# A change to a kernel

A Trainium2 kernel in raw Bass. Each change is traced through the code before it is run; then its result is given, and at the end why.

## The inputs

From the reference program:

~~~python
kernel_name = 'mk_sandwich_d2_jaxref_r8_311a29'
~~~

The reference program's inputs, by name, type and shape:

~~~text
L0_attn_x: float32 [1, 1024, 512]
L0_attn_Wq: float32 [512, 512]
L0_attn_Wkv: float32 [512, 256]
L0_attn_Wo: float32 [512, 512]
L0_attn_bo: float32 [512]
L0_ffn_gate_t: int32 [1792, 512]
L0_ffn_up_t: int32 [1792, 512]
L0_ffn_down_t: int32 [512, 1792]
L0_ffn_gate_s: float32 [1792]
L0_ffn_up_s: float32 [1792]
L0_ffn_down_s: float32 [512]
L1_ffn_gate_w: float32 [1376, 512]
L1_ffn_up_w: float32 [1376, 512]
L1_ffn_down_w: float32 [512, 1376]
L1_ffn_gate_a: float32 [16, 512]
L1_ffn_gate_b: float32 [1376, 16]
L1_ffn_up_a: float32 [16, 512]
L1_ffn_up_b: float32 [1376, 16]
L1_ffn_down_a: float32 [16, 1376]
L1_ffn_down_b: float32 [512, 16]
~~~

## The kernel

This version passes the check below. Parts that the changes do not touch are left out, as marked.

~~~python
from contextlib import ExitStack
import concourse.bass as bass
from concourse import mybir
P = 128
T, D = 1024, 512
NT, ND = T // P, D // P
H, G, HD = 32, 8, 16
REP = H // G
TERMS = ((0, 0), (0, 1), (1, 0), (1, 1), (0, 2), (2, 0))
QROWS = HD * len(TERMS)
MROWS = 3
RING = 3
LEAD = 5
UNITS = REP * (NT // 2) * 3
NEG = -1.0e30
LN_EPS = 1.0e-5
FF0, FF1, RANK = 1792, 1376, 16
N0, N1 = FF0 // P, -(-FF1 // P)
TAIL = FF1 - (N1 - 1) * P
FF1P = N1 * P
# ... lines 21 to 24 left out
CH, SUB = T // 2, 4
# ... lines 26 to 28 left out
def row_tile(pos):
    return NT - 1 - (pos - LEAD) % NT
def unit(pos, h, c):
    before = sum(REP * len(chunks(row_tile(i))) for i in range(pos))
    return before + len(chunks(row_tile(pos))) * h + c
def chunks(qt):
    if qt < NT // 2:
        return [(0, (qt + 1) * P, True)]
    return [(0, D, False), (D, (qt + 1) * P, True)]
class Chain:
    def __init__(self, engine, sem, base=0):
        self.engine, self.sem, self.n = engine, sem, base
# ... lines 41 to 48 left out
def build(nc, x_in, Wq, Wkv, Wo, bo, gate_t, up_t, down_t, gate_s, up_s, down_s,
          gate_w, up_w, down_w, gate_a, gate_b, up_a, up_b, down_a, down_b, dft, power, inverse, out):
    with ExitStack() as ctx:
        def sb(name, shape, dt=F32):
            return ctx.enter_context(nc.sbuf_tensor(name, shape, dt))
        def sem(name):
            return ctx.enter_context(nc.semaphore(name))
        def dram(name, shape, dt=F32):
            return nc.dram_tensor(name, shape, dt, kind="Internal").ap()
        ARENA = 200
        arena = sb("arena", [P, ARENA * 256])
        def room(kib, shape, dt=F32):
            n = 1
            for k in shape:
                n *= k
            words = -(-n * (4 if dt in (F32, I32) else 2) // 4)
            start = int(kib * 256)
            assert start + words <= ARENA * 256
            v = arena[:, start:start + words]
            v = v if dt == F32 else v.bitcast(dt)
            names = "abcd"[:len(shape)]
            if len(shape) > 1:
                v = v.rearrange("p (" + " ".join(names) + ") -> p " + " ".join(names),
                                **{names[i]: shape[i] for i in range(len(shape))})
            return v
# ... lines 74 to 79 left out
        probs = room(80, [2, REP, T])
        qt6 = room(112, [RING, REP, T], BF16)
        kt6 = room(136, [G, T], BF16)
        ctxt = room(152, [ND, T])
        wo = room(168, [ND, D])
        osb = room(176, [T])
        recb = room(180, [T])
        ctxn = room(184, [T])
        vall = room(188, [NT, G, HD])
        junk = room(192, [REP, D], BF16)
# ... lines 90 to 92 left out
        wkv = room(88, [ND, 2 * G * HD])
# ... lines 94 to 99 left out
        prep_dw = [room(16, [FF1]), room(21.5, [FF1])]
        prep_dp = [room(27, [FF1]), room(174.5, [FF1])]
        prep_dn = [room(152, [2, FF1P], F16), room(157.5, [2, FF1P], F16)]
        prep_de = room(163, [FF1])
        prep_pw = room(168.5, [FF1])
# ... lines 105 to 107 left out
        w1d = room(37, [2, N1, D], F16)
        spec = room(59, [2, ND, CH])
        sq = room(75, [2, CH])
        w1g = room(80, [2, ND, FF1], F16)
        w1u = room(101.5, [2, ND, FF1], F16)
# ... lines 113 to 125 left out
        mx = sb("mx", [P, REP, NT])
        mx2 = sb("mx2", [P, REP, NT // 2])
        mr = sb("mr", [P, REP, NT])
# ... lines 129 to 132 left out
        ident = sb("ident", [P, P])
# ... lines 134 to 138 left out
        qp_d = dram("qp_d", [3, H * HD, T], BF16)
        kp_d = dram("kp_d", [3, G * HD, T], BF16)
        mt_d = dram("mt_d", [G, P, P], BF16)
        den_d = dram("den_d", [G, REP, T])
        rec_d = dram("rec_d", [G, REP, T])
        ps = ctx.enter_context(nc.psum_tensor("ps", [P, 8, 512], F32))
        s_bank = lambda u: ps[:, u % 2, :]
        st_bank = lambda n: ps[:, 2 + 2 * (n % 2):4 + 2 * (n % 2), :]
        o_bank = ps[:, 6:8, :]
        o_flat = o_bank.rearrange("p b n -> p (b n)")
        x_loaded, wkv_loaded, wq_loaded, wo_loaded = [sem("x_loaded0"), sem("x_loaded1")], sem("wkv_loaded"), sem("wq_loaded"), sem("wo_loaded")
        ident_ready, ident_zero = sem("ident_ready"), sem("ident_zero")
        strip_ready = sem("strip_ready")
        dve_passed, pool_passed, sp_passed = sem("dve_passed"), sem("pool_passed"), sem("sp_passed")
        dve_chain, pool_chain = sem("dve_chain"), sem("pool_chain")
        xn_ready, xnt_psum, xnt_ready = sem("xn_ready"), sem("xnt_psum"), sem("xnt_ready")
        wk_ready = sem("wk_ready")
        proj_psum, v_psum, v_ready = sem("proj_psum"), sem("v_psum"), sem("v_ready")
        piece0, proj_free, pieces_ready, pieces_stored = sem("piece0"), sem("proj_free"), sem("pieces_ready"), [sem("pieces_stored0"), sem("pieces_stored1")]
        res_ready, piece1 = sem("res_ready"), sem("piece1")
        kt_loaded, qt_loaded, ones_ready = sem("kt_loaded"), sem("qt_loaded"), sem("ones_ready")
        s_ready, s_taken = sem("s_ready"), sem("s_taken")
        m3_ready, mt_ready, mt_stored, m_loaded = sem("m3_ready"), sem("mt_ready"), sem("mt_stored"), sem("m_loaded")
# ... lines 162 to 168 stand in the diff
            link(nc.vector.tensor_scalar(r.bitcast(I32), v.bitcast(I32), -0.5, float(0x5F3759DF), ALU.mult, ALU.add))
            for _ in range(3):
                link(nc.vector.tensor_tensor(nw[:, 0, 0:n], v, r, ALU.mult))
                link(nc.vector.tensor_tensor(nw[:, 1, 0:n], nw[:, 0, 0:n], r, ALU.mult))
                link(nc.vector.tensor_scalar(nw[:, 2, 0:n], nw[:, 1, 0:n], -0.5, 1.5, ALU.mult, ALU.add))
                link(nc.vector.tensor_tensor(r, r, nw[:, 2, 0:n], ALU.mult))
        XS, WS, TS = 2.0 ** 10, 2.0 ** 8, 2.0 ** 10
        EXPONENT = 0x7F800000
        y_ready, y_free = sem("y_ready"), sem("y_free")
        tr_done = [sem(f"tr_done{j}") for j in range(8)]
        nat_ready = sem("nat_ready")
        rows_loaded = sem("rows_loaded")
# ... lines 181 to 187 stand in the diff
        prep_stored = [sem("prep_stored0"), sem("prep_stored1")]
        exps_ready, pw_stored, pw_loaded = sem("exps_ready"), sem("pw_stored"), sem("pw_loaded")
        prep_chain = sem("prep_chain")
        pd_loaded, pd_done, pd_stored = [sem("pd_loaded0"), sem("pd_loaded1")], sem("pd_done"), [sem("pd_stored0"), sem("pd_stored1")]
        drow_stored, drow_loaded = sem("drow_stored"), sem("drow_loaded")
        w1_loaded = [sem(f"w1_loaded{i}") for i in range(3)]
        tables_loaded = sem("tables_loaded")
        gu_ready, gu_free, sg_ready, hs_ready, hi_ready, hid_ready, down_done = (
            sem("gu_ready"), sem("gu_free"), sem("sg_ready"), sem("hs_ready"), sem("hi_ready"), sem("hid_ready"), sem("down_done"))
        f_ready, f_taken, sq_ready, sqh_ready, sqp_ready, c_ready = (
            sem("f_ready"), sem("f_taken"), sem("sq_ready"), sem("sqh_ready"), sem("sqp_ready"), sem("c_ready"))
        top_ready, e_ready = sem("top_ready"), sem("e_ready")
        wf_ready, wf_taken, prod_ready, prodh_ready, prodp_ready = (
# ... lines 201 to 204 left out
        lora_d = dram("lora_d", [2, FF1, D])
        lorad_d = dram("lorad_d", [D, FF1])
        w1n_d = dram("w1n_d", [4, FF1, D], F16)
        w1dn_d = dram("w1dn_d", [2, D, FF1P], F16)
        pw_d = dram("pw_d", [FF1P])
        drow_d = dram("drow_d", [D])
        row_b = sb("row_b", [P, D], F32)
        sc0 = sb("sc0", [P, 4, N0])
        ex0 = sb("ex0", [P, 4, N0])
        e1 = sb("e1", [P, 2, N1])
        ie1 = sb("ie1", [P, 2, 1])
        gs1 = sb("gs1", [P, N1])
        r1 = sb("r1", [P, N1])
        pw1 = sb("pw1", [P, N1])
        f1 = sb("f1", [P, ND])
        top = sb("top", [P, 8])
        ntop = sb("ntop", [P, 2])
        etop = sb("etop", [P, 8])
# ... lines 223 to 241 stand in the diff
                sp.dma_start(lora_nat[m][0:TAIL, N1 - 1, :], b[full:FF1, :]).then_inc(lora_in, 16)
# ... lines 243 to 248 stand in the diff
        def transposes(sp, use, dst):
            for i in range(SUB):
                sp.wait_ge(nat_ready, SUB * use + i + 1)
                for piece in range(2):
                    sp.dma_start_transpose(dst(piece)[:, :, i * P:(i + 1) * P], nat[:, piece, i, :]).then_inc(tr_done[use], 16)
        def prep_load(sp, ht, b, h):
            for m, w in enumerate((gate_w, up_w)):
                sp.dma_start(prep_w[0:h, b, m, :], w[bass.ds(ht * P, h), :]).then_inc(prep_loaded[b], 16)
            sp.dma_start(prep_p[0:h, b, :, :], lora_d[:, bass.ds(ht * P, h), :].rearrange("m p d -> p m d")).then_inc(prep_loaded[b], 16)
        def prep_store(sp, ht, b, h):
            sp.wait_ge(prep_done, 2 * (ht + 1))
            sp.dma_start(w1n_d[:, bass.ds(ht * P, h), :].rearrange("i p d -> p i d"), prep_n[0:h, b, :, :]).then_inc(prep_stored[b], 16)
        def down_load(sp, o):
            sp.dma_start(prep_dw[o % 2], down_w[o * P:(o + 1) * P, :]).then_inc(pd_loaded[o % 2], 16)
            sp.dma_start(prep_dp[o % 2], lorad_d[o * P:(o + 1) * P, :]).then_inc(pd_loaded[o % 2], 16)
        def sp_rest(sp):
            sp.wait_ge(lora_stored[0], 16 * 19)
            sp.wait_ge(lora_stored[1], 16 * 19)
# ... lines 267 to 270 left out
            sp.wait_ge(y_free, 4 * 2)
            sp.dma_start(row_b[:, :], down_s.rearrange("(a d) -> a d", a=1).broadcast_to([P, D])).then_inc(rows_loaded, 16)
            with sp.Fori(0, (N1 - 3) // 2) as pair:
# ... lines 274 to 276 left out
            prep_store(sp, N1 - 3, 0, P)
            prep_load(sp, N1 - 1, 0, TAIL)
            prep_store(sp, N1 - 2, 1, P)
            prep_store(sp, N1 - 1, 0, TAIL)
# ... lines 281 to 285 left out
            sp.dma_start(prep_pw[:, :], pw_d[0:FF1].rearrange("(a n) -> a n", a=1).broadcast_to([P, FF1])).then_inc(pw_loaded, 16)
# ... lines 287 to 299 left out
            sp.wait_ge(prep_stored[0], 16 * (N1 // 2 + 1))
            sp.wait_ge(prep_stored[1], 16 * (N1 // 2))
            for m, w in enumerate((w1g, w1u)):
# ... lines 303 to 308 left out
            sp.wait_ge(y_free, 4 * 4)
# ... lines 310 to 321 left out
        def norm_add(dve, link, q, k, c, take, use):
            for i in range(SUB):
                dve.wait_ge(y_ready, SUB * q + i + 1)
                take(i).then_inc(y_free, 1)
            dve.wait_ge(y_free, SUB * k + SUB)
# ... lines 327 to 382 left out
        def prepare_hidden(dve, link):
            link(nc.vector.memset(e1[:, :, :], 1.0))
            def tile(ht, b, h, use):
                chain = Chain(dve, prep_chain, PREP_LINKS * ht)
                w, p, e = prep_w[0:h, b, :, :], prep_p[0:h, b, :, :], e1[0:h, :, bass.ds(ht, 1)]
                dve.wait_ge(prep_loaded[b], 48 * (use + 1))
                chain(nc.vector.tensor_tensor(p, p, w, ALU.add))
                chain(nc.vector.tensor_reduce(e, p, mybir.AxisListType.X, ALU.max, apply_absolute_value=True))
                exponent(chain, e, e, 2.0 ** -60)
                inverse_of(chain, ie1[0:h, :, :], e, 8)
                if not isinstance(use, int) or use > 0:
                    dve.wait_ge(prep_stored[b], 16 * use)
                for m in range(2):
                    chain.later(nc.vector.tensor_scalar(prep_n[0:h, b, 2 * m, :], p[:, m, :], ie1[0:h, m, :], None, ALU.mult))
                chain.settle()
# ... lines 398 to 402 left out
            with dve.Fori(1, (N1 - 1) // 2) as pair:
                for b in range(2):
                    tile(2 * pair + b, b, P, pair)
            tile(N1 - 1, 0, TAIL, (N1 - 1) // 2)
            dve.wait_ge(prep_done, 2 * N1)
# ... lines 408 to 412 left out
        PREP_LINKS = 7
        def prepare_down(dve, link):
            for b in range(2):
                link(nc.vector.memset(prep_dn[b][:, :, FF1:FF1P], 0.0))
            dve.wait_ge(pw_loaded, 16)
            for o in range(ND):
# ... lines 419 to 423 left out
                scaled_pieces(dve, link, prep_de[:, :], f1[:, o:o + 1], ie1[:, 0, :], dn[:, 0, 0:FF1], dn[:, 1, 0:FF1], pd_done,
# ... lines 425 to 427 left out
        def scaled_pieces(dve, link, v, e, ie, high, low, done, stored):
# ... lines 429 to 431 left out
            if stored:
                dve.wait_ge(*stored)
            link(nc.vector.tensor_scalar(high, v, ie, None, ALU.mult))
            nc.vector.scalar_tensor_tensor(out=low, in0=v, scalar=ie, in1=high, op0=ALU.mult, op1=ALU.subtract).then_inc(done, 1)
        def top_lags(dve, link, c):
            for i in range(SUB):
# ... lines 438 to 440 left out
                p = ps[:, 4 + i, :]
                link(nc.vector.tensor_scalar(cr[:, 0:LAGS], p[:, 0:LAGS], 2.0 ** -14, None, ALU.mult))
                nc.vector.tensor_scalar(cr[:, LAGS:D], p[:, D - LAGS:0:-1], 2.0 ** -14, None, ALU.mult).then_inc(y_free, 1)
                dve.wait_ge(y_free, SUB * (4 + c) + i + 1)
# ... lines 445 to 481 left out
        def dve_rest(dve):
# ... lines 483 to 485 left out
            def add_bias(i):
                return nc.vector.tensor_tensor(y[:, i, :], ps[:, 4 + i, :], row_b[:, :], ALU.add)
            def by_row_scale(i):
                return nc.vector.tensor_tensor(y[:, i, :], ps[:, 4 + i, :], row_b[:, :], ALU.mult)
# ... lines 490 to 498 left out
                top_lags(dve, link, c)
            dve.wait_ge(e_ready, 2 * SUB)
            link(nc.vector.reciprocal(rsum[:, :], wsum[:, :]))
            link(nc.vector.tensor_scalar(rsum[:, :], rsum[:, :], 2.0 ** -22, None, ALU.mult))
            link(nc.vector.memset(notdc[:, :], 1.0))
            link(nc.vector.memset(notdc[0:1, :], 0.0))
            for c in range(2):
                spectra(dve, link, c)
            for c in range(2):
                norm_add(dve, link, 4 + c, 6 + c, c,
                         lambda i: nc.vector.tensor_scalar(y[:, i, :], ps[:, 4 + i, :], rsum[:, SUB * c + i:SUB * c + i + 1],
                                                           None, ALU.mult), 6 + c)
# ... lines 511 to 523 stand in the diff
                    continue
                s = stores % 2
                if stores >= 2:
                    act.wait_ge(lora_stored[s], 16 * (stores // 2))
                h, w = (height(0, b), D) if kind == "p" else (P, FF1 // 4)
                nc.scalar.copy(lora_out[0:h, s, 0:w], bank[0:h, 0:w]).then_inc(lora_taken, 1)
                act.wait_ge(lora_taken, k + 1)
                dst = (lora_d[a, b * P:b * P + h, :] if kind == "p"
# ... lines 532 to 537 stand in the diff
            for c in range(2):
                for ft in range(ND):
                    act.wait_ge(f_ready, 4 * c + ft + 1)
                    nc.scalar.activation(spec[:, c, ft, :], ps[:, ft, :], ACT.Copy, scale=1.0 / (XS * TS)).then_inc(f_taken, 1)
                    k = 4 * c + ft
                    if k >= 2:
                        act.wait_ge(sqp_ready, k - 1)
                    nc.scalar.activation(sq[:, k % 2, :], ps[:, ft, :], ACT.Square, scale=1.0 / (4 * XS * TS)).then_inc(sq_ready, 1)
                    if k >= 4:
                        act.wait_ge(c_ready, 4)
                    act.wait_ge(sq_ready, k + 1)
                    nc.scalar.copy(sqp[:, 0, ft, :], sq[:, k % 2, :]).then_inc(sqh_ready, 1)
                for i in range(SUB):
                    k = SUB * c + i
                    act.wait_ge(top_ready, k + 1)
                    nc.scalar.activation(etop[:, 0:TOPK], top[:, 0:TOPK], ACT.Exp, bias=ntop[:, 0:1],
                                         accum_out=wsum[:, k:k + 1]).then_inc(chain, 1)
                    n += 1
                    act.wait_ge(chain, n)
# ... lines 557 to 559 left out
            for c in range(2):
                for ft in range(ND):
# ... lines 562 to 564 left out
                    nc.scalar.activation(wspec[:, ft, :], ps[:, ft, :], ACT.Copy, scale=16.0 / (TS * TS)).then_inc(wf_taken, 1)
                for k in range(4):
                    act.wait_ge(prod_ready, 4 * c + k + 1)
                    if c:
                        act.wait_ge(y_ready, 4 * SUB + SUB)
                    ft = (k // 2) + 2 * (k % 2)
                    nc.scalar.copy(sqp[:, 0, ft, :], prod[:, k % 2, :]).then_inc(prodh_ready, 1)
            for c in range(2):
                act_ffn(act, 2 * N0 + N1 * c, N1, lambda ht: gs1[:, ht], lambda ht: r1[:, ht], TAIL, 2 + c, 6 + c)
        def act_ffn(act, base, tiles, gate_scale, up_scale, tail, before, q):
            def tile(ht, h, first):
# ... lines 576 to 581 left out
                nc.scalar.activation(sg[0:h, b, :], ps[0:h, 2 * b, :], ACT.Silu, scale=gsc[0:h, :]).then_inc(sg_ready, 1)
                nc.scalar.activation(u_sb[0:h, b, :], ps[0:h, 2 * b + 1, :], ACT.Copy, scale=usc[0:h, :]).then_inc(gu_free, 1)
            def high(ht, h, first):
# ... lines 585 to 588 left out
                elif before:
                    act.wait_ge(y_ready, SUB * q)
# ... lines 591 to 602 left out
        def pool_rest(pool):
# ... lines 604 to 615 left out
            for c in range(2):
                pool_ffn(pool, 2 * N0 + N1 * c, N1, TAIL)
        def pool_ffn(pool, base, tiles, tail):
# ... lines 619 to 627 left out
                n = base + ht
                pool.wait_ge(hi_ready, n + 1)
                nc.gpsimd.tensor_tensor(hid[0:h, 1, n % 2, :], hs[0:h, n % 2, :], hid[0:h, 0, n % 2, :], ALU.subtract).then_inc(hid_ready, 1)
            product(0, P, True)
            product(1, P, True)
            low(0, P, True)
            product(2, P, False)
            low(1, P, True)
            with pool.Fori(3, tiles - 1) as ht:
                product(ht, P, False)
                low(ht - 1, P, False)
            product(tiles - 1, tail, False)
            low(tiles - 2, P, False)
# ... lines 641 to 683 stand in the diff
            for c in range(2):
                pe.wait_ge(tr_done[c], 16 * 2 * SUB)
                pe_ffn(pe, N0 * c, N0, P, c, 2 + c, lambda p: w0g, lambda p: w0u, lambda p: w0d, TWO, ((0, 0), (1, 0)))
            pe.wait_ge(tables_loaded, 48)
            pe.wait_ge(gu_free, 2 * N0)
            pe.wait_ge(sg_ready, 2 * N0)
            for c in range(2):
                pe.wait_ge(tr_done[2 + c], 16 * 2 * SUB)
                for ft in range(ND):
                    if c:
                        pe.wait_ge(sq_ready, ft + 1)
                    product(pe, ps[:, ft, :], lambda w, kt: dft_sb[:, w, kt, ft * P:(ft + 1) * P],
                            lambda r, kt: xt[:, c, r, kt, :], f_ready)
                pe.wait_ge(sqp_ready, 4 * (c + 1))
                for i in range(SUB):
                    pe.wait_ge(y_free, SUB * (3 + c) + i + 1)
                    product(pe, ps[:, 4 + i, 0:LAGS], lambda w, kt: sqp[:, w, kt, i * P:(i + 1) * P],
                            lambda r, kt: pow_sb[:, r, kt, :], c_ready)
            for c in range(2):
                pe.wait_ge(tr_done[4 + c], 16 * 2 * SUB)
                pe.wait_ge(sq_ready, 8)
                for ft in range(ND):
                    if c:
                        pe.wait_ge(wf_taken, ft + 1)
                    product(pe, ps[:, ft, :], lambda w, kt: dft_sb[:, w, kt, ft * P:(ft + 1) * P],
                            lambda r, kt: wt[:, r, kt, :], wf_ready)
                pe.wait_ge(prodp_ready, 4 * (c + 1))
                for i in range(SUB):
                    pe.wait_ge(y_free, SUB * (5 + c) + i + 1)
                    product(pe, ps[:, 4 + i, :], lambda w, kt: sqp[:, w, kt, i * P:(i + 1) * P],
                            lambda r, kt: inv_sb[:, r, kt, :], y_ready)
# ... lines 715 to 718 left out
            for c in range(2):
                pe.wait_ge(tr_done[6 + c], 16 * 2 * SUB)
                pe_ffn(pe, 2 * N0 + N1 * c, N1, TAIL, c, 8 + c, lambda p: w1g[:, p], lambda p: w1u[:, p], lambda p: w1d[:, p],
                       THREE, ((0, 0), (1, 0), (0, 1)))
        def product(pe, to, lhs, rhs, ready):
            for kt in range(ND):
                for w, r in THREE:
                    last = nc.tensor.matmul(to, lhs(w, kt), rhs(r, kt), start=(kt, w, r) == (0, 0, 0),
                                            stop=(kt, w, r) == (ND - 1, 1, 0))
            last.then_inc(ready, 1)
        def pe_ffn(pe, base, tiles, tail, c, k, gate, up, down, terms, down_terms):
            def hidden(ht, h, first):
# ... lines 731 to 734 left out
                for o, w in ((0, gate), (1, up)):
                    for kt in range(ND):
                        for t in terms:
                            last = nc.tensor.matmul(ps[0:h, 2 * (n % 2) + o, :], w(t[0])[:, kt, bass.ds(ht * P, h)],
                                                    xt[:, c, t[1], kt, :], start=(kt, t) == (0, terms[0]),
                                                    stop=(kt, t) == (ND - 1, terms[-1]))
                last.then_inc(gu_ready, 1)
            def out_of(ht, h, first, last_tile):
                n = base + ht
                pe.wait_ge(hid_ready, n + 1)
                for i in range(SUB):
                    if first:
                        pe.wait_ge(y_free, SUB * (k - 1) + i + 1)
                    for t in down_terms:
                        last = nc.tensor.matmul(ps[:, 4 + i, :], hid[0:h, t[0], n % 2, i * P:(i + 1) * P], down(t[1])[0:h, ht, :],
                                                start=first and t == down_terms[0], stop=last_tile and t == down_terms[-1])
                    if last_tile:
                        last.then_inc(y_ready, 1)
                if not last_tile:
                    last.then_inc(down_done, 1)
# ... lines 755 to 766 left out
        def for_groups(eng, body):
            body(eng, 0, 0)
            with eng.Fori(1, G - 2) as g:
                body(eng, g, 1)
            body(eng, G - 2, G - 2)
            body(eng, G - 1, G - 1)
        PATHS = "ddmdmdm"
        RECIPROCAL_STEP, NORM_STEP, OUT_STEP = 2, 4, (0, 1)
        def load_q(sp, g):
            for s, (qp, _) in enumerate(TERMS):
                src = qp_d[qp].rearrange("(g h d) t -> g d h t", g=G, h=REP)
                sp.dma_start(qt6[HD * s:HD * (s + 1), g % RING, :, :], src[g]).then_inc(qt_loaded, 16)
        def maxima_path(sp, g):
# ... lines 780 to 787 left out
            sp.dma_start(qt6[QROWS:QROWS + MROWS, g % RING, :, :],
                         mt_d[g, 0:MROWS * REP * NT, :].rearrange("(i r) q -> i (r q)", i=MROWS)
                         .rearrange("i (h t) -> i h t", h=REP)).then_inc(m_loaded, 16)
            yield
        def den_path(sp, g):
            sp.wait_ge(o_taken, g + 1)
            sp.dma_start(den_d[g], osb[HD:P:32, :]).then_inc(den_stored, 16)
            yield
            sp.wait_ge(den_stored, 16 * (g + 1))
            sp.dma_start(dens[:, :], den_d[g].rearrange("h (a b) -> (h a) b", b=32)).then_inc(den_loaded, 16)
            yield
            sp.wait_ge(rec_ready, g + 1)
            sp.dma_start(rec_d[g].rearrange("h (a b) -> (h a) b", b=32), recs[:, :]).then_inc(rec_stored, 16)
            yield
            sp.wait_ge(rec_stored, 16 * (g + 1))
# ... lines 803 to 813 stand in the diff
                    sp.wait_ge(st_ready, 32 * g)
                else:
                    sp.wait_ge(qt_loaded, 2 * 16 * len(TERMS))
                load_q(sp, g + 2)
            m = maxima_path(sp, g + 1) if shape < G - 1 else iter(())
            d = den_path(sp, g - 1) if shape > 0 else iter(())
            for path in PATHS:
                next(m if path == "m" else d, None)
# ... lines 822 to 827 stand in the diff
            if not isinstance(g, int) or g > 0:
                pool.wait_ge(ctx_stored, 16 * REP * g)
            nc.gpsimd.tensor_tensor(ctxn[:, :], osb[:, :], recb[:, :], ALU.mult).then_inc(ctx_ready, 1)
        def pool_group(pool, g, shape):
            for kt in range(NT):
                pool.wait_ge(p_ready, 32 * g + 4 * kt + 4)
                diag = probs[:, kt % 2, :, kt * P:(kt + 1) * P]
                pool.sem_inc(pool_passed)
                nc.gpsimd.affine_select(out=diag, in_=diag, compare_op=ALU.is_ge, fill=0.0, base=0,
                                        pattern=[[0, REP], [1, P]], channel_multiplier=-1).then_inc(masked, 1)
                if kt == 0:
                    if shape > 0:
                        pool.wait_ge(pv_done, NT * g)
                    nc.gpsimd.tensor_copy(vcur[:, :, 0:HD], vall[:, :, g, :]).then_inc(vcur_ready, 1)
                if kt == NORM_STEP and shape > 0:
                    normalise(pool, g - 1)
        def row_max(dve, g, pos, first):
            qt = row_tile(pos)
            for h in range(REP):
                for c, (k0, k1, diagonal) in enumerate(chunks(qt)):
                    u = unit(pos, h, c)
                    dve.wait_ge(s_ready, UNITS * g + u + 1)
                    w = k1 - k0
                    if diagonal:
                        to = mx[:, h, qt:qt + 1] if c == 0 else mx2[:, h, qt - NT // 2:qt - NT // 2 + 1]
                        if pos > 0:
                            dve.wait_ge(s_taken, UNITS * g + unit(pos - 1, h, len(chunks(row_tile(pos - 1))) - 1) + 1)
                        elif not first:
                            dve.wait_ge(s_taken, UNITS * (g - 1) + unit(NT - 1, h, len(chunks(row_tile(NT - 1))) - 1) + 1)
# ... lines 857 to 863 left out
        def max_pieces(dve, g):
# ... lines 865 to 868 left out
            p3 = m3[:, 0:MROWS * REP * NT].rearrange("p (i h t) -> p i h t", i=MROWS, h=REP)
# ... lines 870 to 878 left out
        def ahead(g, kt, shape):
            n = NT + kt + LEAD
            if shape + n // NT >= G:
# ... lines 882 to 888 left out
        def dve_group(dve, g, shape):
            for kt in range(NT):
                to = ahead(g, kt, shape)
# ... lines 892 to 895 left out
                if kt == RECIPROCAL_STEP and shape > 0:
                    reciprocals(dve, g - 1)
        def take_o(act, g):
            act.wait_ge(pv_done, NT * (g + 1))
            if not isinstance(g, int) or g > 0:
                act.wait_ge(ctx_ready, g)
            nc.scalar.copy(osb[:, :], o_flat).then_inc(o_taken, 1)
        def act_group(act, g, shape):
            for kt in range(NT):
                for h in range(REP):
                    n = 32 * g + 4 * kt + h
                    act.wait_ge(st_ready, n + 1)
                    if h == 0 and (kt >= 2 or shape > 0):
                        act.wait_ge(pv_done, NT * g + kt - 1)
                    nc.scalar.activation(probs[:, kt % 2, h, kt * P:T],
                                         st_bank(h).rearrange("p b n -> p (b n)")[:, kt * P:T],
                                         ACT.Exp, scale=HD ** -0.5).then_inc(p_ready, 1)
                    if (kt, h) == OUT_STEP and shape > 0:
                        take_o(act, g - 1)
        def scores(pe, g, pos, h, c, first):
            qt = row_tile(pos)
            u = unit(pos, h, c)
            k0, k1, _ = chunks(qt)[c]
            if u == 0:
                pe.wait_ge(qt_loaded, 16 * len(TERMS) * (g + 1))
            if not first or u >= 2:
                pe.wait_ge(s_taken, UNITS * g + u - 1)
            nc.tensor.matmul(s_bank(u)[:, 0:k1 - k0], qt6[0:QROWS, g % RING, h, qt * P:(qt + 1) * P],
                             kt6[0:QROWS, g, k0:k1], start=True, stop=True).then_inc(s_ready, 1)
        def scores_t(pe, g, kt, h, b, shape):
            n = 4 * kt + h
            if b == kt // 4 and (shape > 0 or n >= 2):
                pe.wait_ge(p_ready, 32 * g + n - 1)
            q0, q1 = max(kt * P, b * 512), (b + 1) * 512
            last = nc.tensor.matmul(st_bank(h)[:, b, q0 - b * 512:512], kt6[0:QROWS + MROWS, g, kt * P:(kt + 1) * P],
                                    qt6[0:QROWS + MROWS, g % RING, h, q0:q1], start=True, stop=True)
            if b == 1:
                last.then_inc(st_ready, 1)
        def row_ranges(kt):
            return [(max(q, kt * P), q + 2 * P) for q in range(T - 2 * P, kt * P - 2 * P, -2 * P)]
        def weighted(pe, g, kt, i, shape):
            q0, q1 = row_ranges(kt)[i]
            b, last_range = q0 // 512, i == len(row_ranges(kt)) - 1
            if i == 0:
                pe.wait_ge(p_ready, 32 * g + 4 * kt + 4)
                if kt == 0:
                    pe.wait_ge(vcur_ready, g + 1)
                    if shape > 0:
                        pe.wait_ge(o_taken, g)
            if last_range:
                pe.wait_ge(masked, NT * g + kt + 1)
            for h in range(REP):
                last = nc.tensor.matmul(o_bank[32 * h:32 * h + 32, b, q0 - b * 512:q1 - b * 512], vcur[:, kt, :],
                                        probs[:, kt % 2, h, q0:q1], start=kt == 0 and q1 % 512 == 0, stop=(kt + 1) * P == (b + 1) * 512,
                                        tile_position=(0, 32 * h))
            if last_range:
                last.then_inc(pv_done, 1)
        def pe_group(pe, g, shape):
            pe.wait_ge(m_loaded, 16 * (g + 1))
            for kt in range(NT):
                to = ahead(g, kt, shape)
                halves = 2 if kt < NT // 2 else 1
                for slot in range(REP * halves):
                    h, half = divmod(slot, halves)
                    if to:
                        scores(pe, *to, h, half, False)
                    scores_t(pe, g, kt, h, half if halves == 2 else 1, shape)
                    if slot in SUM_SLOTS[kt]:
                        i = SUM_SLOTS[kt].index(slot)
                        if kt > 0:
                            weighted(pe, g, kt - 1, i, shape)
                        elif shape > 0:
                            weighted(pe, g - 1, NT - 1, i, 1)
        SUM_SLOTS = ((2,), (3, 4, 6, 7), (3, 4, 6, 7), (3, 5, 7), (1, 2, 3), (2, 3), (2, 3), (2,))
        @block.sync
        def _(sp):
            for half in range(2):
                sp.dma_start(x[:, 4 * half:4 * half + 4, :], x_in[0].rearrange("(t p) d -> p t d", p=P)[:, 4 * half:4 * half + 4, :]).then_inc(x_loaded[half], 16)
            sp.dma_start(wkv, Wkv.rearrange("(c p) n -> p c n", p=P)).then_inc(wkv_loaded, 16)
            sp.dma_start(wq, Wq.rearrange("(c p) n -> p c n", p=P)).then_inc(wq_loaded, 16)
            for upper in range(2):
# ... lines 977 to 982 stand in the diff
                    dst = kp_d[i] if j == 0 else qp_d[i, (j - 1) * P:j * P, :]
                    sp.dma_start(dst, pc[i][:, j % 2, :]).then_inc(pieces_stored[j % 2], 16)
                if j == 0:
                    sp.wait_ge(pieces_stored[0], 48)
                    for s, (_, kp) in enumerate(TERMS):
                        sp.dma_start(kt6[HD * s:HD * (s + 1), :, :],
                                     kp_d[kp].rearrange("(g d) t -> d g t", g=G)).then_inc(kt_loaded, 16)
                if j == 1:
                    sp.wait_ge(pieces_stored[1], 48)
                    load_q(sp, 0)
                    sp.wait_ge(qt_loaded, 16 * len(TERMS))
            sp.wait_ge(pieces_stored[0], 48 * 3)
            sp.wait_ge(pieces_stored[1], 48 * 2)
            sp_early(sp)
            load_q(sp, 1)
            for _ in maxima_path(sp, 0):
                pass
            sp_group(sp, 0, 0)
            with sp.Fori(1, ND + 1) as g:
                sp_group(sp, g, 1)
            sp_group(sp, ND + 1, 1, 1)
# ... lines 1004 to 1013 stand in the diff
            nc.gpsimd.memset(ident[:, :], 0.0).then_inc(ident_zero, 1)
            pool.wait_ge(ident_zero, 1)
            nc.gpsimd.affine_select(out=ident[:, :], in_=ident[:, :], compare_op=ALU.not_equal, fill=1.0,
                                    base=0, pattern=[[-1, P]], channel_multiplier=1).then_inc(ident_ready, 1)
            nc.gpsimd.memset(strip[:, :], 0.0).then_inc(pool_chain, 1)
            pool.wait_ge(pool_chain, 1)
            nc.gpsimd.affine_select(out=strip[:, D - P:D], in_=strip[:, D - P:D], compare_op=ALU.is_ge, fill=NEG,
                                    base=0, pattern=[[-1, P]], channel_multiplier=1).then_inc(strip_ready, 1)
            pool.wait_ge(x_loaded[1], 16)
            for i, w in enumerate((gate_t, up_t, down_t)):
                pool.dma_start(w16_d[i], w).then_inc(w0_cast[i], 16)
            nc.gpsimd.memset(vcur[:, :, HD:HD + 1], 1.0).then_inc(pool_chain, 1)
            nc.gpsimd.memset(vcur[:, :, HD + 1:32], 0.0).then_inc(pool_chain, 1)
# ... lines 1027 to 1029 left out
            pool.wait_ge(v_ready, 1)
            for_groups(pool, pool_group)
            normalise(pool, G - 1)
            pool_rest(pool)
        @block.vector
        def _(dve):
# ... lines 1036 to 1051 left out
            for j in range(1 + ND):
                b = j % 2
                dve.wait_ge(piece0, j + 1)
                nc.vector.tensor_tensor(res[:, b, :], ps[:, 2 * b + 0:2 * b + 2, :].rearrange("p b n -> p (b n)"), pc[0][:, b, :],
# ... lines 1056 to 1060 left out
            for pos in range(NT):
                row_max(dve, 0, pos, True)
            max_pieces(dve, 0)
            for pos in range(LEAD):
                row_max(dve, 1, pos, False)
            for_groups(dve, dve_group)
            reciprocals(dve, G - 1)
            dve_rest(dve)
        @block.scalar
        def _(act):
            act.wait_ge(wkv_loaded, 16)
            nc.scalar.copy(wk.rearrange("p c (g d) -> p c g d", g=G),
                           wkv.rearrange("p c (g two d) -> p c g two d", g=G, two=2)[:, :, :, 0, :]).then_inc(wk_ready, 1)
            for t in range(NT):
                act.wait_ge(xnt_psum, t + 1)
                nc.scalar.copy(xnt[:, :, t * P:(t + 1) * P],
                               ps[:, t, :].rearrange("p (c q) -> p c q", c=ND)).then_inc(xnt_ready, 1)
            for j in range(1 + ND):
                b = j % 2
                act.wait_ge(proj_psum, j + 1)
                if j >= 2:
                    act.wait_ge(pieces_stored[b], 48 * (j // 2))
                    act.wait_ge(pieces_ready, j - 1)
                nc.scalar.copy(pc[0][:, b, :], ps[:, 2 * b:2 * b + 2, :].rearrange("p b n -> p (b n)")).then_inc(piece0, 1)
                if j == 0:
# ... lines 1086 to 1091 stand in the diff
        @block.tensor
        def _(pe):
            pe.wait_ge(ident_ready, 1)
            for t in range(NT):
                pe.wait_ge(xn_ready, t + 1)
                for c in range(ND):
                    last = nc.tensor.transpose(ps[:, t, c * P:(c + 1) * P], xn[:, t, c * P:(c + 1) * P], ident[:, :])
                last.then_inc(xnt_psum, 1)
            pe.wait_ge(xnt_ready, NT)
            pe.wait_ge(wkv_loaded, 16)
            kvw = wkv.rearrange("p c (g two d) -> p c g two d", g=G, two=2)
            def project(j, weights):
                for half in range(2):
                    for c in range(ND):
                        last = nc.tensor.matmul(ps[:, 2 * (j % 2) + half, :], weights(c), xnt[:, c, half * 512:(half + 1) * 512],
                                                start=c == 0, stop=c == ND - 1)
                last.then_inc(proj_psum, 1)
            pe.wait_ge(wk_ready, 1)
            project(0, lambda c: wk[:, c, :])
            for t in range(NT):
                for c in range(ND):
                    last = nc.tensor.matmul(ps[:, 4 + t // 4, (t % 4) * P:(t % 4 + 1) * P], xnt[:, c, t * P:(t + 1) * P],
                                            kvw[:, c, :, 1, :], start=c == 0, stop=c == ND - 1)
            last.then_inc(v_psum, 1)
            pe.wait_ge(wq_loaded, 16)
            for j in range(1, 1 + ND):
# ... lines 1118 to 1133 stand in the diff
            weighted(pe, G - 1, NT - 1, 0, 1)
            pe_rest(pe)
def tables():
    import numpy as np
    n, half = np.arange(D), D // 2
    def angle(a, b):
        return 2 * np.pi * (np.outer(a, b) % D) / D
    def in_pieces(a):
        high = a.astype(np.float16)
        return np.stack([high, (a - high).astype(np.float16)])
    f = np.arange(half)
    forward = np.concatenate([np.cos(angle(n, f)), np.sin(angle(n, f))], 1)
    forward[:, half] = np.cos(angle(n, [half]))[:, 0]
# ... lines 1147 to 1156 left out
def kernel(**inputs):
# ... lines 1158 to 1163 left out
    def give(name, a):
        arrays[name] = a
        args.append(nc.dram_tensor(name, a.shape, _mybir.dt.from_np(a.dtype), kind="ExternalInput").ap())
# ... lines 1167 to 1170 left out
    for i, (shape, dtype) in enumerate(_OUTS):
        args.append(nc.dram_tensor(f"out_{i}_dram", shape, _mybir.dt.from_np(_np.dtype(dtype)), kind="ExternalOutput").ap())
# ... lines 1173 to 1175 left out
~~~

## The check

Each version is built for the chip and then run in the instruction-level simulator with its race detector on. The run must end, and the outputs must be finite and agree with the reference within bounds. A version can fail by a data race, a semaphore race, a deadlock, NaN or inf, wrong values, a read of memory that it has not written, or a refusal by the build. The simulator fills memory that was never written with NaN and refuses most reads of bytes that still belong to an earlier tile. The race detector takes semaphore waits and drains, with what follows from them, as order. Queue order serves between TensorE's matmuls and transposes, except in the row-tile case below; on another engine it does not order a compute instruction's write after an earlier compute instruction's read, whatever the distance. It also counts as data races, when nothing orders them, two engines on one PSUM bank and 32-partition quadrant, reads included; two matmuls from different row tiles of one tiling mode into one bank and quadrant; and two Pool instructions in which different Q7 cores both read or both write the same 16 partitions, the cores being counted from each operand's start partition. A wait on an engine's compute instruction covers its earlier compute instructions. Most reads of SBUF or PSUM bytes last written under another tensor's name are refused, padding included.

## Change 1, to the kernel above

~~~diff
--- before.py
+++ after.py
@@ -162,7 +162,7 @@
         st_ready, p_ready, masked, pv_done, vcur_ready = sem("st_ready"), sem("p_ready"), sem("masked"), sem("pv_done"), sem("vcur_ready")
         o_taken, den_stored, den_loaded = sem("o_taken"), sem("den_stored"), sem("den_loaded")
         rec_ready, rec_stored, rec_loaded = sem("rec_ready"), sem("rec_stored"), sem("rec_loaded")
-        ctx_ready, ctx_stored = sem("ctx_ready"), sem("ctx_stored")
+        ctx_ready, ctx_stored, ctx_stored_last = sem("ctx_ready"), sem("ctx_stored"), sem("ctx_stored_last")
         out_done = sem("out_done")
         def rsqrt(link, n):
             v, r = var[:, 0:n], rstd[:, 0:n]
@@ -181,7 +181,7 @@
         scales0_loaded, scales0_ready = sem("scales0_loaded"), sem("scales0_ready")
         w0_cast = [sem(f"w0_cast{i}") for i in range(3)]
         w0_loaded = [sem(f"w0_loaded{i}") for i in range(3)]
-        lora_in, lora_da, lora_ready, lora_taken = sem("lora_in"), sem("lora_da"), sem("lora_ready"), sem("lora_taken")
+        lora_in, lora_ready, lora_taken = sem("lora_in"), sem("lora_ready"), sem("lora_taken")
         lora_stored = [sem("lora_stored0"), sem("lora_stored1")]
         prep_loaded = [sem("prep_loaded0"), sem("prep_loaded1")]
         prep_done = sem("prep_done")
@@ -223,19 +223,21 @@
         wsum = sb("wsum", [P, 8])
         rsum = sb("rsum", [P, 8])
         notdc = sb("notdc", [P, 1])
-        lora_nat = [room(33.25, [N1, RANK]), room(34, [N1, RANK]), room(34.75, [ND, RANK])]
-        lora_bt = [room(16, [FF1]), room(21.5, [FF1]), room(27, [D])]
-        lora_a = [room(29, [D]), room(31, [D]), room(82, [FF1])]
-        lora_out = room(104, [2, D])
+        lora_bt = [room(51, [FF1]), room(56.5, [FF1]), room(62, [D])]
+        lora_a = [room(64, [D]), room(66, [D]), room(68, [FF1])]
+        lora_nat = [room(73.5, [N1, RANK]), room(74.25, [N1, RANK]), room(75, [ND, RANK])]
+        lora_out = room(75.5, [2, D])
         lora_jobs = ([("t", m, j) for m in range(3) for j in range((3, 3, 1)[m])]
                      + [("p", m, j) for m in range(2) for j in range(N1)]
                      + [("d", o, j) for o in range(ND) for j in range(4)])
+        TRANSPOSED = sum(kind == "t" for kind, _, _ in lora_jobs)
         def height(m, n):
             return TAIL if m < 2 and n == N1 - 1 else P
         def sp_early(sp):
             sp.dma_start(sc0[:, 0, :], gate_s.rearrange("(n p) -> p n", p=P), allow_slow_non_contiguous=True).then_inc(scales0_loaded, 16)
             sp.dma_start(sc0[:, 1, :], up_s.rearrange("(n p) -> p n", p=P), allow_slow_non_contiguous=True).then_inc(scales0_loaded, 16)
             sp.dma_start(row_b[:, :], bo.rearrange("(a d) -> a d", a=1).broadcast_to([P, D])).then_inc(rows_loaded, 16)
+        def sp_lora(sp):
             for m, b in enumerate((gate_b, up_b)):
                 full = (N1 - 1) * P
                 sp.dma_start(lora_nat[m][:, 0:N1 - 1, :], b[0:full, :].rearrange("(n p) r -> p n r", p=P)).then_inc(lora_in, 16)
@@ -243,6 +245,7 @@
             sp.dma_start(lora_nat[2][:, :, :], down_b.rearrange("(n p) r -> p n r", p=P)).then_inc(lora_in, 16)
             sp.dma_start(lora_a[0][0:RANK, :], gate_a).then_inc(lora_in, 16)
             sp.dma_start(lora_a[1][0:RANK, :], up_a).then_inc(lora_in, 16)
+            sp.dma_start(lora_a[2][0:RANK, :], down_a).then_inc(lora_in, 16)
         def sp_weights0(sp, i):
             sp.wait_ge(w0_cast[i], 16)
             sp.dma_start_transpose((w0g, w0u, w0d)[i], w16_d[i]).then_inc(w0_loaded[i], 16)
@@ -511,13 +514,11 @@
             dve.wait_ge(drow_loaded, 16)
             for c in range(2):
                 norm_add(dve, link, 6 + c, 8 + c, c, by_row_scale, None)
-        def act_rest(act):
-            chain = sem("act_chain")
-            n = 0
+        def act_lora(act):
             stores = 0
             for k, (kind, a, b) in enumerate(lora_jobs):
                 act.wait_ge(lora_ready, k + 1)
-                bank = ps[:, k % 4, :]
+                bank = ps[:, 4 + k % 4, :]
                 if kind == "t":
                     w = min(4 * P, (FF1, FF1, D)[a] - b * 4 * P)
                     nc.scalar.copy(lora_bt[a][0:RANK, b * 512:b * 512 + w], bank[0:RANK, 0:w]).then_inc(lora_taken, 1)
@@ -532,6 +533,9 @@
                        else lorad_d[a * P:(a + 1) * P, b * w:(b + 1) * w])
                 act.dma_start(dst, lora_out[0:h, s, 0:w]).then_inc(lora_stored[s], 16)
                 stores += 1
+        def act_rest(act):
+            chain = sem("act_chain")
+            n = 0
             act.wait_ge(scales0_ready, 1)
             for c in range(2):
                 act_ffn(act, N0 * c, N0, lambda ht: sc0[:, 2, ht], lambda ht: sc0[:, 3, ht], P, c, 2 + c)
@@ -641,43 +645,44 @@
             low(tiles - 1, tail, False)
         TWO = ((0, 0), (0, 1))
         THREE = ((0, 0), (0, 1), (1, 0))
+        def lora_job(pe, k, kind, a, b):
+            if k >= 4:
+                pe.wait_ge(lora_taken, k - 3)
+            bank = ps[:, 4 + k % 4, :]
+            if kind == "t":
+                for j in range(4 * b, min(4 * b + 4, (N1, N1, ND)[a])):
+                    h = height(a, j)
+                    last = nc.tensor.transpose(bank[0:RANK, (j - 4 * b) * P:(j - 4 * b) * P + h], lora_nat[a][0:h, j, :], ident[0:h, 0:h])
+                last.then_inc(lora_ready, 1)
+                return
+            pe.wait_ge(lora_taken, max(k - 3, TRANSPOSED))
+            if kind == "p":
+                h = height(0, b)
+                nc.tensor.matmul(bank[0:h, :], lora_bt[a][0:RANK, b * P:b * P + h], lora_a[a][0:RANK, :],
+                                 start=True, stop=True).then_inc(lora_ready, 1)
+            else:
+                w = FF1 // 4
+                nc.tensor.matmul(bank[:, 0:w], lora_bt[2][0:RANK, a * P:(a + 1) * P], lora_a[2][0:RANK, b * w:(b + 1) * w],
+                                 start=True, stop=True).then_inc(lora_ready, 1)
         def pe_rest(pe):
-            pe.wait_ge(lora_in, 16 * 7)
+            pe.wait_ge(wo_loaded, 32)
+            pe.wait_ge(ctx_stored, 16 * REP * (G - 1))
             pe.wait_ge(p_ready, 32 * G)
-            taken = 0
-            for k, (kind, a, b) in enumerate(lora_jobs):
-                if k >= 4:
-                    pe.wait_ge(lora_taken, k - 3)
-                bank = ps[:, k % 4, :]
-                if kind == "t":
-                    for j in range(4 * b, min(4 * b + 4, (N1, N1, ND)[a])):
-                        h = height(a, j)
-                        last = nc.tensor.transpose(bank[0:RANK, (j - 4 * b) * P:(j - 4 * b) * P + h], lora_nat[a][0:h, j, :], ident[0:h, 0:h])
-                    last.then_inc(lora_ready, 1)
-                    continue
-                pe.wait_ge(lora_taken, max(k - 3, 7))
-                if kind == "p":
-                    h = height(0, b)
-                    nc.tensor.matmul(bank[0:h, :], lora_bt[a][0:RANK, b * P:b * P + h], lora_a[a][0:RANK, :],
-                                     start=True, stop=True).then_inc(lora_ready, 1)
-                else:
-                    if (a, b) == (0, 0):
-                        pe.wait_ge(lora_da, 16)
-                    w = FF1 // 4
-                    nc.tensor.matmul(bank[:, 0:w], lora_bt[2][0:RANK, a * P:(a + 1) * P], lora_a[2][0:RANK, b * w:(b + 1) * w],
-                                     start=True, stop=True).then_inc(lora_ready, 1)
-            pe.wait_ge(wo_loaded, 32)
-            pe.wait_ge(ctx_stored, 16 * REP * G)
-            pe.wait_ge(o_taken, G)
-            for c in range(2):
-                for i in range(SUB):
-                    if c:
-                        pe.wait_ge(y_free, i + 1)
-                    for kt in range(ND):
-                        last = nc.tensor.matmul(ps[:, 4 + i, :], ctxt[:, kt, (SUB * c + i) * P:(SUB * c + i + 1) * P], wo[:, kt, :],
-                                                start=kt == 0, stop=kt == ND - 1)
-                    last.then_inc(y_ready, 1)
-            pe.wait_ge(lora_taken, len(lora_jobs))
+            def out_rows(c, i, chunks_of_ctx):
+                for kt in chunks_of_ctx:
+                    last = nc.tensor.matmul(ps[:, 4 + i, :], ctxt[:, kt, (SUB * c + i) * P:(SUB * c + i + 1) * P], wo[:, kt, :],
+                                            start=kt == 0, stop=kt == ND - 1)
+                return last
+            for i in range(SUB):
+                if i == 2:
+                    pe.wait_ge(o_taken, G)
+                out_rows(0, i, range(ND - 1))
+            pe.wait_ge(ctx_stored_last, 16 * REP)
+            for i in range(SUB):
+                out_rows(0, i, [ND - 1]).then_inc(y_ready, 1)
+            for i in range(SUB):
+                pe.wait_ge(y_free, i + 1)
+                out_rows(1, i, range(ND)).then_inc(y_ready, 1)
             for i in range(3):
                 pe.wait_ge(w0_loaded[i], 16)
             pe.wait_ge(scales0_ready, N0)
@@ -803,11 +808,11 @@
             for h in range(REP):
                 sp.dma_start(recb[32 * h:32 * h + 32, :], rec_d[g, h:h + 1, :].broadcast_to([32, T])).then_inc(rec_loaded, 16)
             yield
-        def ctx_store(sp, g, upper):
+        def ctx_store(sp, g, upper, stored=None):
             sp.wait_ge(ctx_ready, g + 1)
             for h in range(REP):
                 at = REP * HD * upper + HD * h
-                sp.dma_start(ctxt[at:at + HD, g - ND * upper, :], ctxn[32 * h:32 * h + HD, :]).then_inc(ctx_stored, 16)
+                sp.dma_start(ctxt[at:at + HD, g - ND * upper, :], ctxn[32 * h:32 * h + HD, :]).then_inc(stored or ctx_stored, 16)
         def sp_group(sp, g, shape, upper=0):
             if shape < G - 2:
                 if shape > 0:
@@ -822,6 +827,9 @@
             if shape > 0:
                 ctx_store(sp, g - 1, upper)
             if shape in (0, G - 2, G - 1):
+                if shape == G - 2:
+                    for b in range(2):
+                        sp.wait_ge(lora_stored[b], 16 * 19)
                 sp_weights0(sp, (0, G - 2, G - 1).index(shape))
         def normalise(pool, g):
             pool.wait_ge(rec_loaded, 16 * REP * (g + 1))
@@ -977,6 +985,7 @@
                 half = slice(upper * D // 2, (upper + 1) * D // 2)
                 sp.dma_start(wo[upper * P // 2:(upper + 1) * P // 2, :, :],
                              Wo[half, :].rearrange("(c p) n -> p c n", p=P // 2)).then_inc(wo_loaded, 16)
+            sp_lora(sp)
             for j in range(1 + ND):
                 sp.wait_ge(pieces_ready, j + 1)
                 for i in range(3):
@@ -1004,10 +1013,9 @@
             sp_group(sp, G - 2, G - 2, 1)
             sp_group(sp, G - 1, G - 1, 1)
             sp.wait_ge(pv_done, NT * G)
-            sp.dma_start(lora_a[2][0:RANK, :], down_a).then_inc(lora_da, 16)
             for _ in den_path(sp, G - 1):
                 pass
-            ctx_store(sp, G - 1, 1)
+            ctx_store(sp, G - 1, 1, ctx_stored_last)
             sp_rest(sp)
         @block.gpsimd
         def _(pool):
@@ -1086,6 +1094,7 @@
                     act.wait_ge(v_psum, 1)
                     nc.scalar.copy(vall[:, :, :, :].rearrange("p t g d -> p (t g d)"),
                                    ps[:, 4:6, :].rearrange("p b n -> p (b n)")).then_inc(v_ready, 1)
+            act_lora(act)
             for_groups(act, act_group)
             take_o(act, G - 1)
             act_rest(act)
@@ -1118,16 +1127,25 @@
                 if j >= 2:
                     pe.wait_ge(res_ready, j - 1)
                 project(j, lambda c: wq[:, c, (j - 1) * P:j * P])
+            jobs = [(k, *job) for k, job in enumerate(lora_jobs)]
+            pe.wait_ge(lora_in, 16 * 8)
+            pe.wait_ge(v_ready, 1)
+            for _ in range(TRANSPOSED):
+                lora_job(pe, *jobs.pop(0))
             pe.wait_ge(kt_loaded, 16 * len(TERMS))
             pe.wait_ge(res_ready, 1 + ND)
-            for pos in range(NT):
-                for h in range(REP):
-                    for c in range(len(chunks(row_tile(pos)))):
-                        scores(pe, 0, pos, h, c, True)
-            for pos in range(LEAD):
-                for h in range(REP):
-                    for c in range(len(chunks(row_tile(pos)))):
-                        scores(pe, 1, pos, h, c, False)
+            n = 0
+            for g, last_pos in ((0, NT), (1, LEAD)):
+                for pos in range(last_pos):
+                    for h in range(REP):
+                        for c in range(len(chunks(row_tile(pos)))):
+                            scores(pe, g, pos, h, c, g == 0)
+                            n += 1
+                            if n % 2 == 0 and jobs:
+                                lora_job(pe, *jobs.pop(0))
+            for job in jobs:
+                lora_job(pe, *job)
+            pe.wait_ge(lora_taken, len(lora_jobs))
             pe.wait_ge(ones_ready, 1)
             pe.wait_ge(v_ready, 1)
             for_groups(pe, pe_group)
~~~

### Trace

1. Hunks in order.
- Semaphore `ctx_stored_last` is added and `lora_da` is dropped.
- `lora_bt`, `lora_a`, `lora_nat` and `lora_out` move to KiB 51 to 79.5. `TRANSPOSED` is added.
- `sp_early` is split: the LoRA loads become `sp_lora`, which gains `down_a`.
- `act_rest` loses its LoRA loop to `act_lora`, and its banks go from 0..3 to 4..7.
- PE gets `lora_job`. `pe_rest` loses the LoRA loop and splits the output projection through `out_rows`.
- `ctx_store` takes a semaphore. `sp_group` waits on `lora_stored` at shape G-2.
- SP calls `sp_lora` before the pieces loop, drops the late `down_a` load and signals the last context store on `ctx_stored_last`.
- ACT calls `act_lora` before its groups. PE interleaves LoRA jobs with the first scores.

2. Do the new rooms overlap one another?
- FF1 = 1376 fp32 is 5504 B, or 5.375 KiB.
- `lora_bt`: 51–56.375, 56.5–61.875, 62–64.
- `lora_a`: 64–66, 66–68, 68–73.375.
- `lora_nat`: 11*16*4 = 704 B from 73.5 and again from 74.25, then 256 B at 75.
- `lora_out`: 75.5–79.5. `probs` starts at 80.
They are disjoint.

3. Who else uses 51–80 in this period? The rooms of x, xn, xnt, pc, res, wq and w0g/w0u/w0d are in left-out lines. In the old version the LoRA jobs used 16–35 after attention and ahead of the FFN, which reads the w0 data loaded in SP's groups, so w0 lies outside 16–35. Each w0 tensor is 1792*4*2 B = 14 KiB. The new wait at G-2 fits w0u and w0d being the tensors that cover this area. Whether an early buffer or w0g touches 51–80 is not visible and remains a residual risk.

4. Does that G-2 wait cover the w0u and w0d writes? Stores number 22 "p" plus 16 "d" = 38, so each slot gets 19 and `16 * 19` is the exact total. The last store follows its `lora_taken`, which follows the matmul. Earlier LoRA matmuls and ACT copies are covered by the same chain. Both transposes, at G-2 and G-1, come after the wait on SP.

5. Does the `lora_in` count agree? Gate and up give two loads each, making 4. Adding nat[2] and three `lora_a` loads gives 8. PE waits `16 * 8`, the full sum, so no partial set of completions can meet it. `lora_a[2]` is now covered too, which replaces `lora_da`.

6. PSUM at the first jobs.
- Job 0 writes bank 4, last read by ACT's v copy, and PE has `pe.wait_ge(v_ready, 1)`.
- Banks 6 and 7 were last read by the xnt copies, closed by `xnt_ready >= NT`.
- Projection uses 0..3 and scores use `u % 2`, so DVE reads of banks 0 and 1 never share a bank with ACT's LoRA reads.

7. Bank reuse. Job 4 returns to bank 4 and waits `lora_taken >= 1`, the count after job 0. Middle job 20 waits 17, reached when job 16 is copied. Last job 44 waits 41, reached by job 40. The first "p" job, k=7, waits max(4,7)=7, so every transposed factor is in `lora_bt`. The transpose for gate b=2 covers 128+128+96 = 352 columns, and ACT copies 1376-1024 = 352.

8. Are all jobs issued? Group 0 has 48 units. Group 1 at positions 0..4 has row tiles 4,3,2,1,0, so 8+16 = 24 units. The total is 72, giving 36 jobs at even n. The list is 45 with 7 popped first, so 38 remain and 2 run in the trailing loop. Order is preserved and matches ACT's order.

9. Deadlock? At job 4 PE needs ACT to have reached `act_lora`. ACT's pieces loop needs `proj_psum`, already issued, plus `pieces_ready` from DVE and stores from SP. SP's pieces loop waits on pieces and its own DMAs. Group 1 scores need `qt_loaded` 192, from `load_q(sp, 1)`, which does not depend on LoRA. `s_taken` incrementers are in left-out lines, but ACT's printed code has none, so delaying ACT should not hold them. ACT then enters its groups after all 45 copies, and PE needs only those before its groups. No cycle appears.

10. `lora_out` slots: at stores=2, slot 0 waits 16. At stores=37, slot 1 waits 16*18, which the eighteen prior stores supply. The copy therefore follows the DMA read, and the DMA is issued after `lora_taken >= k+1`. One store is in flight per semaphore, which respects the Trainium skill's DMA page rule that only the full count shows a DMA has landed.

11. Attention takes banks 2..5 and 6..7. `pe.wait_ge(lora_taken, len(lora_jobs))` before `for_groups` orders ACT's reads of 4..7 ahead of them.

12. Which orders disappear because LoRA no longer follows attention? SP formerly inferred PE progress from `lora_stored`. It still executes `sp.wait_ge(pv_done, NT * G)` before its tail, which covers all PE attention reads. ACT has `take_o` waiting on the same count. DVE's last reciprocals follow `o_taken` through the den loads. FFN writes to banks 0 and 1 follow `m_loaded` for group 7, hence its maxima; banks 2 and 3 follow `p_ready` 256.

13. Output projection, early part. With c=0, i=0 and 1 write banks 4 and 5, last read by ACT exps: `p_ready >= 256` covers them. Banks 6 and 7 are written for i=2,3 after `o_taken >= G`, the final osb copy. Both `o_taken` and `p_ready` reach their totals on ACT without this PE work.

14. Are chunks 0..2 of `ctxt` complete then? Groups 0..3 go to partitions 0–63, chunks 0..3. Groups 4..7 go to 64–127, chunks 0..3. Chunks 0..2 need groups 0..2 and 4..6. `ctx_stored` reaches 16*4*7 = 448 after group 6, exactly the wait. Chunk 3 needs group 7, closed by `ctx_stored_last >= 64` from four DMAs. The late writes touch chunk 3 only, disjoint bytes from the early reads.

15. Accumulation: each i owns a bank, with start at kt=0 and stop at kt=3. No other matmul enters banks 4..7 between, so the bits that the PSUM page says a start clears per bank and quadrant stay with their group. `y_ready` still steps 1..8 in the same order, and c=1 waits `y_free` i+1.

16. Other `ctx_stored` waits: Pool's highest is 16*REP*7 = 448 for group 7, still reachable. Left-out lines might hold a wait for the old total 512; none is printed.

17. Row tiles: LoRA operands start at partition 0 and keep their banks apart from scores, so no pair from different row tiles meets in one bank. The score operands also start at partition 0.

18. Weighing: every printed count and bank closes. The riskiest new access is the early output projection reading `ctxt` chunks 0..2 while group 7's context is still being stored, closed by `pe.wait_ge(ctx_stored, 16 * REP * (G - 1))` and the later `ctx_stored_last` wait. The unseen part is what occupies KiB 51–80 early; if anything failed it would be a data race there. The forecast is a pass.

Verdict before the run: it passes the check (chance of passing: 82 in 100).

### Result

The version passed the check.

## Why change 1 passed

A near version deadlocked:

~~~text
DeadlockException: Deadlock detected!
simulate(): machine quiescent with 6 timeline(s) still parked — deadlock:
  The program has branches, so an instruction said to be still to come may never run.
  Core 0: ACT is stuck at I-3574 (EventSemaphore, just before kernel.py:530): lora_ready (Sem172) is 43 and must be >= 44. Everything found on this core that adds to it has run; PE I-4929 (Matmult, kernel.py:665) is the last in program order.
  Core 0: DVE is stuck at I-1520 (TensorReduce, kernel.py:870): s_ready (Sem130) is 72 and must be >= 73. PE I-4935 (Matmult, kernel.py:931) would add 1, but comes 2 instructions after I-4933, where PE is stuck; 119 more instructions would add to it.
[cut]
~~~

From that version to this one:

~~~diff
--- before.py
+++ after.py
@@ -1144,4 +1144,6 @@
                             if n % 2 == 0 and jobs:
                                 lora_job(pe, *jobs.pop(0))
+            for job in jobs:
+                lora_job(pe, *job)
             pe.wait_ge(lora_taken, len(lora_jobs))
             pe.wait_ge(ones_ready, 1)
~~~

The easiest break is the number of LoRA jobs. `lora_jobs` holds 7 "t", 22 "p" and 16 "d" entries, 45 in all. PE pops 7 before the scores. The score loop makes 48 + 24 = 72 units and pops on every even `n`, which is 36 jobs. Two are left, and `for job in jobs: lora_job(pe, *job)` issues them. Only then can `pe.wait_ge(lora_taken, len(lora_jobs))` be met.

The near version lacks that trailing loop. Its message fits: `lora_ready` stops at 43 = 7 + 36, and ACT waits for 44 in `act.wait_ge(lora_ready, k + 1)` at k = 43. ACT's copies stop at 43, so PE's wait for `lora_taken` 45 cannot pass. The message puts PE at I-4933 without quoting its wait; it is likely this one. `s_ready` is 72, every unit of the early score loop. DVE needs 73, which PE adds only in its groups, behind the stuck instruction.

The message and the code give this rule: a wait must be reachable from increments issued before it or on an engine that is not blocked by it. The order of the two leftover jobs also matches ACT's order in `lora_jobs`.

On a chip. No chip run of this version is shown, and a pass in the simulator leaves that open.

The trace in hindsight. The forecast was right. Step 8 decided it: 72 units, 36 pops, 38 jobs after the first 7, and two in the trailing loop; all recount correctly. Step 9 then closes the ACT and PE cycle with "all 45 copies". Step 3 rested on left-out rooms and guessed from the G-2 wait which w0 tensors cover KiB 51 to 80; the pass settles that the detector found no overlap race there. Steps 9 and 16 noted unseen `s_taken` increments and possible waits for the old `ctx_stored` total; the completed run settles that neither blocks.

To carry over. When a job list is drained inside another loop, count the pops against the list length, and check that the leftovers are issued before the wait for the full count.
